# A change to a kernel

A Trainium2 kernel in Tile for eight cores. Each change is traced through the code before it is run; then its result is given, and at the end why.

## The inputs

From the reference program:

~~~python
kernel_name = 'mk_flamingo_gated_d1_seqx_r8_1554b9'
~~~

The reference program's inputs, by name, type and shape, before any split over the cores:

~~~text
x: bfloat16 [64, 64, 256]
ctx_2048: bfloat16 [64, 64, 256]
g_xattn: bfloat16 [1]
g_ffn: bfloat16 [1]
L0_ffn_w_router: bfloat16 [256, 16]
L0_ffn_w_gate: bfloat16 [16, 256, 128]
L0_ffn_w_up: bfloat16 [16, 256, 128]
L0_ffn_w_down: bfloat16 [16, 128, 256]
L0_ffn_w_sh_gate: bfloat16 [256, 704]
L0_ffn_w_sh_up: bfloat16 [256, 704]
L0_ffn_w_sh_down: bfloat16 [704, 256]
L0_ffn_w_sh_expert_gate: bfloat16 [256, 1]
~~~

## The kernel

This version passes the check below. Lines that stand in the diff are not repeated here, as marked.

~~~python
import numpy as np
import ml_dtypes
from concourse import mybir
from concourse.libnrt import (
    PhysicalAddress,
    get_dma_mask_from_physical,
)
BF = mybir.dt.bfloat16
F32 = mybir.dt.float32
ACTF = mybir.ActivationFunctionType
ALU = mybir.AluOpType
AX = mybir.AxisListType
# ... lines 13 to 23 stand in the diff
    q = p % 64
    k = np.arange(64)
    c[:, 256:320] = np.where(k[None, :] > q[:, None], -200.0, 0.0)
# ... lines 27 to 33 stand in the diff
    out = outs[0][:, :, :]
# ... lines 35 to 47 stand in the diff
        cc = es.enter_context(
            tc.collective(
                replica_groups=[list(range(8))], shared_outs=[land[:]], sems=3
            )
# ... lines 52 to 72 stand in the diff
            in_=ins["L0_ffn_w_router"].rearrange("(p k) e -> p k e", k=2),
        )
        nc.sync.dma_start(
            out=wr[:, :, 16:17],
            in_=ins["L0_ffn_w_sh_expert_gate"].rearrange("(p k) e -> p k e", k=2),
        )
        wg = cp.tile([128, 16, 2, 128], BF, name="wg")
        wu = cp.tile([128, 16, 2, 128], BF, name="wu")
        wd = cp.tile([128, 16, 256], BF, name="wd")
        wsg = cp.tile([128, 2, 768], BF, name="wsg")
        wsu = cp.tile([128, 2, 768], BF, name="wsu")
        wsd = cp.tile([128, 6, 256], BF, name="wsd")
        gv = ins["L0_ffn_w_gate"].rearrange("e (p k) f -> p e k f", k=2)
        uv = ins["L0_ffn_w_up"].rearrange("e (p k) f -> p e k f", k=2)
        dv = ins["L0_ffn_w_down"].rearrange("e f h -> f e h")
        wsdv = ins["L0_ffn_w_sh_down"]
        for c in range(4):
            s = slice(4 * c, 4 * c + 4)
            nc.sync.dma_start(out=wg[:, s], in_=gv[:, s])
            nc.sync.dma_start(out=wu[:, s], in_=uv[:, s])
        nc.sync.dma_start(
            out=wsg[:, :, 0:704],
            in_=ins["L0_ffn_w_sh_gate"].rearrange("(p k) f -> p k f", k=2),
        )
        nc.sync.dma_start(
            out=wsu[:, :, 0:704],
            in_=ins["L0_ffn_w_sh_up"].rearrange("(p k) f -> p k f", k=2),
        )
        for c in range(2):
            s = slice(8 * c, 8 * c + 8)
            nc.sync.dma_start(out=wd[:, s], in_=dv[:, s])
        nc.sync.dma_start(
# ... lines 105 to 114 stand in the diff
        nc.scalar.activation(warm[:], mhalf[:], ACTF.Exp)
        vd = cp.tile([128, 8, 8, 2, 17], BF, name="vd")
        nc.gpsimd.memset(vd[:], 0.0)
        for d in range(2):
            ps = slice(64 * d, 64 * d + 64)
            nc.gpsimd.memset(vd[ps, :, :, d, 16:17], 1.0)
        nc.vector.memset(wsg[:, :, 704:768], 0.0)
        nc.vector.memset(wsu[:, :, 704:768], 0.0)
        nc.vector.memset(wsd[64:128, 5, :], 0.0)
        hm32 = cp.tile([128, 4], F32, name="hm32")
# ... lines 125 to 371 stand in the diff
        for ep in range(8):
            groups.append([(wg[:, e], wu[:, e], wd[:, e, :], e) for e in (2 * ep, 2 * ep + 1)])
        for sp in range(3):
            grp = []
            for s in (2 * sp, 2 * sp + 1):
                fs = slice(128 * s, 128 * s + 128)
# ... lines 378 to 429 stand in the diff
                rank = arm.logical % 8
                base = arm.logical - rank
                if rank != 0:
                    ph = logical_to_phys(base, arm.node_id_4)
                    pa = PhysicalAddress.from_phys(ph, node_id=arm.node_id_4)
                    cc.remote_dma(
                        land[:, rank, ts, :],
                        ob[:, ts, :],
                        remote_sem=cc.sems[idx],
                        pid=pa.pnc,
                        routing_id=pa.rid,
                        dma_engine_mask=get_dma_mask_from_physical(arm.pa.phys, ph),
                    )
                else:
                    if idx == 0:
                        cc.wait_entry_barrier(synchronizes=[land[:]])
                    total = 0
                    for r in range(1, 8):
                        ps = logical_to_phys(base + r, arm.node_id_4)
                        total += bin(
                            get_dma_mask_from_physical(ps, arm.pa.phys)
                        ).count("1")
                    nc.sync.dma_start(out=outv[:, 0, ts, :], in_=ob[:, ts, :])
                    cc.wait_inc(cc.sems[idx], total, acquire=[land[:, :, ts, :]])
                    if n == 1:
                        nc.sync.dma_start(
                            out=outv[:, 1:8, t0, :], in_=land[:, 1:8, t0, :]
                        )
                    else:
                        for t in range(t0, t0 + n):
# ... lines 460 to 512 stand in the diff
    from concourse.libnrt import logical_to_physical_core_id
    return logical_to_physical_core_id(lg, node, trn_type="TRN2")
~~~

## The check

Each version is built for the chip and then run in the instruction-level simulator with its race detector on. The run must end, and the outputs must be finite and agree with the reference within bounds. A version can fail by a data race, a semaphore race, a deadlock, NaN or inf, wrong values, a read of memory that it has not written, or a refusal by the build. The simulator fills memory that was never written with NaN and refuses most reads of bytes that still belong to an earlier tile. Tile gives a tile its slot at its first write; tiles of one tag take their slots in the order in which the code first writes them, while other ready work may be reordered; a deadlock over slots is found when the kernel is built. The race detector takes semaphore waits and drains, with what follows from them, as order. Queue order serves between TensorE's matmuls and transposes, except in the row-tile case below; on another engine it does not order a compute instruction's write after an earlier compute instruction's read, whatever the distance. It also counts as data races, when nothing orders them, two engines on one PSUM bank and 32-partition quadrant, reads included; two matmuls from different row tiles of one tiling mode into one bank and quadrant; and two Pool instructions in which different Q7 cores both read or both write the same 16 partitions, the cores being counted from each operand's start partition. A wait on an engine's compute instruction covers its earlier compute instructions. Most reads of SBUF or PSUM bytes last written under another tensor's name are refused, padding included.

## Change 1, to the kernel above

~~~diff
--- before.py
+++ after.py
@@ -13,11 +13,34 @@
 ENG = mybir.EngineType
 NT = 4
 NH = 2
+ORDER = """
+tm0 bn0 bn1 kt0 sm0 ag0 ag1 kT0@a bn3 sm1 eps0 km0@v kt1 pw1_0 kt3 kT1@a kT3@a bn2 kt2
+ap1_0 km3@g kT2@a ag2 ag3 qt0 ap1_1 eps1 qT0@a km1@v qt1 ss0 qT1@a tt0 mxa0 ss1 pw1_1
+tgx mxb0 V3 ap1_3 nt0 tgf mxa1 sm3 V0 nm0@a qt3 ts0 mxb1 qT3@a V1 ss3 ex0 ap1_2 km2@g
+nt1 qt2 mxa3 tm1 nm1@a tt1 qT2@a mxb3 ts1 av0 ex1 sm2 rc0 nt3 V2 ss2 mu0 nm3@a tm3 mxa2
+ad0@g av1 tt3 rc1 ts3 b2_0 tm2 mu1 ex3 tt2 mxb2 ad1@g g2_0 nt2 e2_0 b2_1 av3 pw0 nm2@a
+g2_1 rc3 ts2 e2_1 l2_0 pw1 ex2 mu3 ht0 l2_1 ad3@g hc0@v ht1 av2 hc1@v b2_3 lo0 gu0_8 rc2
+g2_3 lc0@v mu2 e2_3 ad2@g gu0_0 si0_8 pw3 b2_2 a1_0_8 gu0_6 si0_0 g2_2 l2_3 e2_2 a1_0_0
+lo1 gu0_4 pw2 si0_6 lc1@a l2_2 R0_5 R0_1 gu0_7 a1_0_6 si0_4 R0_2 R0_3 a1_0_4 R0_6@g ht2
+R0_4 gu0_9 si0_7 R0_8 hc2@v R0_7 a1_0_7 lo2 ht3 si0_9 gu0_10 R0_9 hc3@v lc2@a R0_10
+a1_0_9 lo3 gu1_2 R0_11 si0_10 R0_16 lc3@v R0_12 R1_1 R1_5 R0_13 R1_3 a1_0_10 R0_14@g
+R1_4 gu1_8 si1_2 R1_8 R1_2 R1_16 R0_15 R1_6@g a1_1_2 gu1_9 si1_8 R0_17 R1_9 R1_7 R1_10
+a1_1_8 gu1_1 si1_9 R1_11 R1_12 a1_1_9 cp0 gu1_5 si1_1 R1_13 R1_14@g ct0@a a1_1_1 gu1_3
+si1_5 R1_15 R1_17 a1_1_5 gu1_6 si1_3 a1_1_3 gu1_10 si1_6 a1_1_6 gu0_5 si1_10 a1_1_10
+gu0_1 si0_5 a2_0_0@g a1_0_5 gu0_2 si0_1 a2_0_4@g a1_0_1 gu1_7 si0_2 a2_0_1@g a1_0_2 cp1
+accB0 gu0_3 si1_7 a2_0_6@v a2_0_7@g a2_0_5@v a1_1_7 gu1_0 si0_3 ct1@v a2_0_2@g a2_0_10@v
+a2_0_9@v accA dn0_1 si1_0 a1_0_3 dn0_4 a1_1_0 a2_0_3@g dn0_6 a2_0_8@v dn0_0 dn0_9 dn0_5
+dn0_7 dn0_10 dn0_8 a2_1_1@v a2_1_0@g dn0_2 dn1_0_1 dn0_3 a2_1_3@v a2_1_2@g dn1_0_0 finA
+dn1_0_3 gu1_4 a2_1_7@v a2_1_9@g a2_1_6@v a2_1_10@v dn1_0_7 si1_4 dn1_0_6 a2_1_8@v
+a2_1_5@g dn1_0_2 dn1_0_9 a1_1_4 dn1_0_10 dn1_0_8 a2_1_4@g accB1 dn1_1_1 dn1_1_8 dn1_0_5
+dn1_1_5 dn1_1_7 dn1_0_4 dn1_1_4 finB0 dn1_1_3 dn1_1_10 dn1_1_9 dn1_1_2 dn1_1_6 dn1_1_0
+finB1
+"""
 def input_shard_spec():
     b = ("core_a", "core_b", "hbm")
     return {"x": (b, None, None), "ctx_2048": (b, None, None)}
 def _consts():
-    c = np.zeros((128, 340), np.float32)
+    c = np.zeros((128, 404), np.float32)
     c[:, 0:128] = np.eye(128)
     c[:, 128:256] = 200.0 * np.eye(128)
     p = np.arange(128)
@@ -27,7 +50,13 @@
     for j in range(4):
         c[:, 320 + j] = ((p % 64) // 16 == j).astype(np.float32)
     c[:, 324:340] = np.arange(16)[None, :]
+    c[:, 340:404] = np.where(q[:, None] > k[None, :], -200.0, 0.0)
     return c.astype(ml_dtypes.bfloat16)
+def _selectors():
+    c = np.zeros((128, 8, 64), np.float32)
+    for r in range(2):
+        c[64 * r + np.arange(8), np.arange(8), :] = 1.0
+    return c.reshape(128, 512).astype(ml_dtypes.bfloat16)
 def kernel(tc, ins, outs):
     nc = tc.nc
     ins = {k: v[tuple(slice(None) for _ in v.shape)] for k, v in ins.items()}
@@ -35,13 +64,14 @@
     x = ins["x"].flatten_outer_dims()
     ctx = ins["ctx_2048"].flatten_outer_dims()
     consts = nc.inline_tensor(_consts(), name="attn_consts")
+    selectors = nc.inline_tensor(_selectors(), name="attn_selectors")
     from contextlib import ExitStack
     with ExitStack() as es:
         cp = es.enter_context(tc.sbuf_pool(name="const", bufs=1))
-        wp = es.enter_context(tc.sbuf_pool(name="work", bufs=3))
-        ap_ = es.enter_context(tc.sbuf_pool(name="act", bufs=4))
-        a1p = es.enter_context(tc.sbuf_pool(name="act1", bufs=12))
-        a2p = es.enter_context(tc.sbuf_pool(name="act2", bufs=14))
+        wp = es.enter_context(tc.sbuf_pool(name="work", bufs=4))
+        ap_ = es.enter_context(tc.sbuf_pool(name="act", bufs=6))
+        a1p = es.enter_context(tc.sbuf_pool(name="act1", bufs=22))
+        a2p = es.enter_context(tc.sbuf_pool(name="act2", bufs=22))
         ps_sc = es.enter_context(tc.psum_pool(name="ps_sc", bufs=3))
         ps_w = es.enter_context(tc.psum_pool(name="ps_w", bufs=2))
         land = cp.tile([128, 8, NT, 256], BF, name="land")
@@ -52,21 +82,24 @@
         )
         xt = cp.tile([128, NT, 256], BF, name="xt")
         kt_in = cp.tile([128, NT, 256], BF, name="kt_in")
-        cst = cp.tile([128, 340], BF, name="cst")
+        cst = cp.tile([128, 404], BF, name="cst")
         xv = x.rearrange("(t p) d -> p t d", p=128)
         cv = ctx.rearrange("(t p) d -> p t d", p=128)
+        nc.scalar.dma_start(out=cst[:], in_=consts[:, :])
         nc.sync.dma_start(out=xt[:, 0:2, :], in_=xv[:, 0:2, :])
-        nc.scalar.dma_start(out=cst[:], in_=consts[:, :])
         nc.sync.dma_start(out=kt_in[:, 0:2, :], in_=cv[:, 0:2, :])
         nc.sync.dma_start(out=xt[:, 2:4, :], in_=xv[:, 2:4, :])
         nc.sync.dma_start(out=kt_in[:, 2:4, :], in_=cv[:, 2:4, :])
         vraw = cp.tile([128, 8, 256], BF, name="vraw")
         cb_v = ctx.rearrange("(b k) d -> k b d", k=64)
         for d in range(2):
-            nc.scalar.dma_start(out=vraw[64 * d : 64 * d + 64, :, :], in_=cb_v)
+            nc.sync.dma_start(out=vraw[64 * d : 64 * d + 64, :, :], in_=cb_v)
+        sel = cp.tile([128, 8, 64], BF, name="sel")
+        nc.scalar.dma_start(out=sel[:].rearrange("p a k -> p (a k)"), in_=selectors[:, :])
         gx = cp.tile([128, 1], BF, name="gx")
         gf = cp.tile([128, 1], BF, name="gf")
         nc.sync.dma_start(out=gx[:], in_=ins["g_xattn"].unsqueeze(0).to_broadcast([128, 1]))
+        nc.sync.dma_start(out=gf[:], in_=ins["g_ffn"].unsqueeze(0).to_broadcast([128, 1]))
         wr = cp.tile([128, 2, 17], BF, name="wr")
         nc.sync.dma_start(
             out=wr[:, :, 0:16],
@@ -105,10 +138,12 @@
             out=wsd[:, 0:5, :], in_=wsdv[0:640, :].rearrange("(t p) h -> p t h", p=128)
         )
         nc.sync.dma_start(out=wsd[0:64, 5, :], in_=wsdv[640:704, :])
-        nc.sync.dma_start(out=gf[:], in_=ins["g_ffn"].unsqueeze(0).to_broadcast([128, 1]))
         ident = cst[:, 0:128]
         ident200 = cst[:, 128:256]
         maskneg = cst[:, 256:320]
+        masknegT = cst[:, 340:404]
+        zz = cp.tile([128, 512], BF, name="zz")
+        nc.vector.memset(zz[:], 0.0)
         mhalf = cp.tile([128, 2], F32, name="mhalf")
         nc.vector.memset(mhalf[:], -0.5)
         warm = cp.tile([128, 2], F32, name="warm")
@@ -125,247 +160,370 @@
         nc.vector.tensor_copy(hm32[:], cst[:, 320:324])
         iota = cp.tile([128, 16], F32, name="iota")
         nc.gpsimd.tensor_copy(iota[:], cst[:, 324:340])
-        def build_v(b2):
-            bs = slice(2 * b2, 2 * b2 + 2)
-            for d in range(2):
-                ps = slice(64 * d, 64 * d + 64)
-                nc.gpsimd.tensor_copy(
-                    vd[ps, bs, :, d, 0:16],
-                    vraw[ps, bs, :].rearrange("p b (m d e) -> p b m d e", d=2, e=16)[
-                        :, :, :, d, :
-                    ],
-                )
         tgx = cp.tile([128, 1], F32, name="tgx")
         tgf = cp.tile([128, 1], F32, name="tgf")
         x1 = cp.tile([128, NT, 256], F32, name="x1")
         hT = cp.tile([128, NH, 2, 256], BF, name="hT")
         lg = cp.tile([128, NT, 17], F32, name="lg")
-        def moments(src, mv, var):
-            st = wp.tile([128, 6], F32, name="st")
-            nc.vector.bn_stats(st[:], src)
-            nc.vector.bn_aggr(mv, st[:])
-            nc.vector.tensor_scalar(var, mv[:, 1:2], 1e-5, None, ALU.add)
-        st_ = [dict() for _ in range(NT)]
-        def ln1(t0):
-            mv = wp.tile([128, 2, 2], F32, name="mva")
-            rs = wp.tile([128, 2], F32, name="rsa")
-            for i in range(2):
-                moments(xt[:, t0 + i, :], mv[:, i], rs[:, i : i + 1])
-            nc.gpsimd.tensor_tensor(rs[:], rs[:], mhalf[:], ALU.pow)
-            for i in range(2):
-                hn = wp.tile([128, 256], BF, name="hn")
-                nc.gpsimd.tensor_scalar(
-                    hn[:],
-                    xt[:, t0 + i, :],
+        nmxs = [cp.tile([128, 2, 64], BF, name=f"nmx{t}") for t in range(NT)]
+        for t in range(NT):
+            (nc.vector if t < 2 else nc.gpsimd).memset(nmxs[t][:], 0.0)
+        cb = [cp.tile([128, 17, 256], BF, name=f"cb{h}") for h in range(NH)]
+        V, P, A = nc.vector, nc.gpsimd, nc.scalar
+        step = {}
+        T = {}
+        def on(*names):
+            def reg(f):
+                for n in names:
+                    step[n] = f
+                return f
+            return reg
+        def copy(eng, dst, src):
+            if eng is A:
+                A.copy(dst, src)
+            else:
+                eng.tensor_copy(dst, src)
+        def attention(t):
+            h, i = t // 2, t % 2
+            qsl = [slice(0, 64), slice(64, 128)]
+            @on(f"bn{t}")
+            def _(e):
+                if ("st", h) not in T:
+                    T["st", h] = wp.tile([128, 2, 6], F32, name="sta")
+                    T["mv", h] = wp.tile([128, 2, 2], F32, name="mva")
+                    T["rs", h] = wp.tile([128, 2], F32, name="rsa")
+                V.bn_stats(T["st", h][:, i], xt[:, t, :])
+            @on(f"ag{t}")
+            def _(e):
+                V.bn_aggr(T["mv", h][:, i], T["st", h][:, i])
+            if i == 1:
+                @on(f"eps{h}")
+                def _(e):
+                    V.tensor_scalar(T["rs", h][:], T["mv", h][:, :, 1], 1e-5, None, ALU.add)
+                @on(f"pw1_{h}")
+                def _(e):
+                    P.tensor_tensor(T["rs", h][:], T["rs", h][:], mhalf[:], ALU.pow)
+            @on(f"kt{t}")
+            def _(e):
+                T["kps", t] = ps_w.tile([128, 2, 128], BF, name="kps", tag="w")
+                for g in range(2):
+                    nc.tensor.transpose(
+                        T["kps", t][:, g, :], kt_in[:, t, 128 * g : 128 * g + 128], ident
+                    )
+            @on(f"kT{t}")
+            def _(e):
+                T["kT", t] = wp.tile([128, 2, 128], BF, name="kT")
+                copy(e, T["kT", t][:], T["kps", t][:])
+            @on(f"km{t}")
+            def _(e):
+                kT = T["kT", t]
+                km = T["km", t] = wp.tile([128, 4, 2, 128], BF, name="km")
+                if e is V:
+                    for j in range(4):
+                        V.tensor_scalar(km[:, j], kT[:], hm32[:, j : j + 1], None, ALU.mult)
+                else:
+                    e.tensor_tensor(
+                        km[:].rearrange("p j g k -> p j (g k)"),
+                        kT[:]
+                        .rearrange("p g k -> p (g k)")
+                        .unsqueeze(1)
+                        .to_broadcast([128, 4, 256]),
+                        cst[:, 320:324].unsqueeze(2).to_broadcast([128, 4, 256]),
+                        ALU.mult,
+                    )
+            @on(f"ap1_{t}")
+            def _(e):
+                mv, rs = T["mv", h], T["rs", h]
+                T["hn", t] = wp.tile([128, 256], BF, name="hn")
+                V.tensor_scalar(
+                    T["hn", t][:],
+                    xt[:, t, :],
                     mv[:, i, 0:1],
                     rs[:, i : i + 1],
                     ALU.subtract,
                     ALU.mult,
                 )
-                st_[t0 + i].update(hn=hn)
-        def s0k(t):
-            kps = ps_w.tile([128, 2, 128], BF, name="kps", tag="w")
-            for g in range(2):
-                nc.tensor.transpose(
-                    kps[:, g, :], kt_in[:, t, 128 * g : 128 * g + 128], ident
-                )
-            kT = wp.tile([128, 2, 128], BF, name="kT")
-            nc.scalar.copy(kT[:], kps[:])
-            km = wp.tile([128, 4, 2, 128], BF, name="km")
-            for j in range(4):
-                nc.vector.tensor_scalar(
-                    km[:, j], kT[:], hm32[:, j : j + 1], None, ALU.mult
-                )
-            st_[t].update(km=km)
-        def s0q(t):
-            hn = st_[t]["hn"]
-            qps = ps_w.tile([128, 2, 128], BF, name="qps", tag="w")
-            for g in range(2):
-                nc.tensor.transpose(
-                    qps[:, g, :], hn[:, 128 * g : 128 * g + 128], ident
-                )
-            qT = wp.tile([128, 2, 128], BF, name="qT")
-            nc.scalar.copy(qT[:], qps[:])
-            st_[t].update(qT=qT)
-        def s1(t):
-            km, qT = st_[t]["km"], st_[t]["qT"]
-            sc = ps_sc.tile([128, 2, 2, 4, 64], F32, name="sc", tag="sc")
-            for r in range(2):
-                nc.tensor.matmul(
-                    sc[:, r].rearrange("p a b k -> p (a b) k"),
-                    ident200,
-                    maskneg.unsqueeze(1).to_broadcast([128, 8, 64]),
-                    start=True,
-                    stop=True,
-                )
-            for b in range(2):
-                qs = slice(64 * b, 64 * b + 64)
+            @on(f"qt{t}")
+            def _(e):
+                T["qps", t] = ps_w.tile([128, 2, 128], BF, name="qps", tag="w")
                 for g in range(2):
+                    nc.tensor.transpose(
+                        T["qps", t][:, g, :], T["hn", t][:, 128 * g : 128 * g + 128], ident
+                    )
+            @on(f"qT{t}")
+            def _(e):
+                T["qT", t] = wp.tile([128, 2, 128], BF, name="qT")
+                copy(e, T["qT", t][:], T["qps", t][:])
+            def mask(dst, m):
+                for c in qsl:
                     for r in range(2):
-                        rs_ = slice(64 * r, 64 * r + 64)
                         nc.tensor.matmul(
-                            sc[qs, r, g],
-                            qT[rs_, g, qs],
-                            km[rs_, :, g, qs],
-                            start=False,
+                            dst[c, r],
+                            ident200[qsl[r], qsl[r]],
+                            m[qsl[r]].unsqueeze(1).to_broadcast([64, 8, 64]),
+                            start=True,
                             stop=True,
                             skip_group_check=True,
                         )
-            nmx = wp.tile([128, 16], BF, name="nmx")
-            nc.vector.tensor_reduce(
-                nmx[:],
-                sc[:].rearrange("p r a b k -> p (r a b) k"),
-                AX.X,
-                ALU.max,
-                negate=True,
-            )
-            nps = ps_w.tile([16, 128], BF, name="nps", tag="w")
-            nc.tensor.transpose(nps[:], nmx[:], ident)
-            nmT = wp.tile([16, 128], BF, name="nmT")
-            nc.vector.tensor_copy(nmT[:], nps[:])
-            for r in range(2):
-                nc.tensor.matmul(
-                    sc[:, r].rearrange("p a b k -> p (a b) k"),
-                    nmT[:],
-                    cst[0:16, 8 * r : 8 * r + 8].unsqueeze(2).to_broadcast([16, 8, 64]),
-                    start=False,
-                    stop=True,
-                    skip_group_check=True,
-                )
-            pe = wp.tile([128, 2, 2, 2, 128], BF, name="pe")
-            nc.scalar.activation(
-                pe[:].rearrange("p r a b k -> p (r a b k)"),
-                sc[:].rearrange("p r a b k -> p (r a b k)"),
-                ACTF.Exp,
-                scale=0.25,
-            )
-            st_[t].update(pe=pe)
-        def s2(t):
-            pe = st_[t]["pe"]
-            pps = ps_w.tile([128, 8, 128], BF, name="pps", tag="w")
-            for g in range(2):
+            @on(f"sm{t}")
+            def _(e):
+                T["sc", t] = ps_sc.tile([128, 2, 2, 4, 64], F32, name="sc", tag="sc")
+                mask(T["sc", t][:].rearrange("p r a b k -> p r (a b) k"), maskneg)
+            @on(f"ss{t}")
+            def _(e):
+                km, qT, sc = T["km", t], T["qT", t], T["sc", t]
+                for g in range(2):
+                    for b in range(2):
+                        for r in range(2):
+                            nc.tensor.matmul(
+                                sc[qsl[b], r, g],
+                                qT[qsl[r], g, qsl[b]],
+                                km[qsl[r], :, g, qsl[b]],
+                                start=False,
+                                stop=True,
+                                skip_group_check=True,
+                            )
+            def row_max(r):
+                V.tensor_reduce(
+                    nmxs[t][:, r, 0:8],
+                    T["sc", t][:, r].rearrange("p a b k -> p (a b) k"),
+                    AX.X,
+                    ALU.max,
+                    negate=True,
+                )
+            on(f"mxa{t}")(lambda e: row_max(0))
+            on(f"mxb{t}")(lambda e: row_max(1))
+            @on(f"nt{t}")
+            def _(e):
+                T["nps", t] = ps_w.tile([128, 128], BF, name="nps", tag="w")
+                nc.tensor.transpose(
+                    T["nps", t][:], nmxs[t][:].rearrange("p r a -> p (r a)"), ident
+                )
+            @on(f"nm{t}")
+            def _(e):
+                T["nmT", t] = wp.tile([128, 128], BF, name="nmT")
+                copy(e, T["nmT", t][:], T["nps", t][:])
+            @on(f"tm{t}")
+            def _(e):
+                T["sct", t] = ps_sc.tile([128, 2, 2, 2, 2, 64], F32, name="sct", tag="sc")
+                mask(T["sct", t][:].rearrange("p r g j b q -> p r (g j b) q"), masknegT)
+            @on(f"tt{t}")
+            def _(e):
+                km, qT, sct = T["km", t], T["qT", t], T["sct", t]
+                for g in range(2):
+                    for b in range(2):
+                        for jp in range(2):
+                            for d in range(2):
+                                for r in range(2):
+                                    nc.tensor.matmul(
+                                        sct[qsl[d], r, g, jp, b],
+                                        km[qsl[r], 2 * jp + d, g, qsl[b]],
+                                        qT[qsl[r], g, qsl[b]],
+                                        start=False,
+                                        stop=True,
+                                        skip_group_check=True,
+                                    )
+            @on(f"ts{t}")
+            def _(e):
+                nmT, sct = T["nmT", t], T["sct", t]
+                for g in range(2):
+                    for jp in range(2):
+                        for d in range(2):
+                            for r in range(2):
+                                nc.tensor.matmul(
+                                    sct[qsl[d], r, g, jp].rearrange("p b q -> p (b q)"),
+                                    sel[qsl[r], 4 * g + 2 * jp + d, :],
+                                    nmT[qsl[r], :],
+                                    start=False,
+                                    stop=True,
+                                    skip_group_check=True,
+                                )
+            @on(f"ex{t}")
+            def _(e):
+                T["pT", t] = wp.tile([128, 2, 2, 2, 128], BF, name="pT")
+                A.activation(
+                    T["pT", t][:].rearrange("p r g j q -> p (r g j q)"),
+                    T["sct", t][:].rearrange("p r g j b q -> p (r g j b q)"),
+                    ACTF.Exp,
+                    scale=0.25,
+                )
+            @on(f"V{t}")
+            def _(e):
+                bs = slice(2 * t, 2 * t + 2)
+                for d in range(2):
+                    P.tensor_copy(
+                        vd[qsl[d], bs, :, d, 0:16],
+                        vraw[qsl[d], bs, :].rearrange(
+                            "p b (m d e) -> p b m d e", d=2, e=16
+                        )[:, :, :, d, :],
+                    )
+            @on(f"av{t}")
+            def _(e):
+                pT = T["pT", t]
+                av = T["av", t] = ps_w.tile([128, 16, 17], F32, name="av", tag="w")
                 for r in range(2):
-                    for jp in range(2):
-                        nc.tensor.transpose(
-                            pps[:, 4 * g + 2 * r + jp, :], pe[:, r, g, jp, :], ident
-                        )
-            pT = wp.tile([128, 8, 128], BF, name="pT")
-            nc.scalar.copy(pT[:], pps[:])
-            av = ps_w.tile([128, 16, 17], F32, name="av", tag="w")
-            for m in range(8):
-                for b in range(2):
-                    qs = slice(64 * b, 64 * b + 64)
+                    for g in range(2):
+                        for jp in range(2):
+                            m = 4 * g + 2 * r + jp
+                            for b in range(2):
+                                nc.tensor.matmul(
+                                    av[qsl[b], 2 * m : 2 * m + 2, :].rearrange(
+                                        "p a e -> p (a e)"
+                                    ),
+                                    pT[:, r, g, jp, qsl[b]],
+                                    vd[:, 2 * t + b, m].rearrange("p a e -> p (a e)"),
+                                    start=True,
+                                    stop=True,
+                                )
+            @on(f"rc{t}")
+            def _(e):
+                T["rsum", t] = wp.tile([128, 16], F32, name="rsum")
+                V.reciprocal(T["rsum", t][:], T["av", t][:, :, 16])
+            @on(f"mu{t}")
+            def _(e):
+                V.scalar_tensor_tensor(
+                    x1[:, t].rearrange("p (h e) -> p h e", e=16),
+                    T["av", t][:, :, 0:16],
+                    tgx[:, 0:1],
+                    T["rsum", t][:].unsqueeze(2).to_broadcast([128, 16, 16]),
+                    ALU.mult,
+                    ALU.mult,
+                )
+            @on(f"ad{t}")
+            def _(e):
+                e.tensor_tensor(x1[:, t], x1[:, t], xt[:, t], ALU.add)
+            @on(f"b2_{t}")
+            def _(e):
+                T["st2", t] = wp.tile([128, 6], F32, name="stb")
+                V.bn_stats(T["st2", t][:], x1[:, t])
+            @on(f"g2_{t}")
+            def _(e):
+                T["mv2", t] = wp.tile([128, 2], F32, name="mvb")
+                V.bn_aggr(T["mv2", t][:], T["st2", t][:])
+            @on(f"e2_{t}")
+            def _(e):
+                T["rs2", t] = wp.tile([128, 1], F32, name="rsb")
+                V.tensor_scalar(T["rs2", t][:], T["mv2", t][:, 1:2], 1e-5, None, ALU.add)
+            @on(f"pw{t}")
+            def _(e):
+                P.tensor_tensor(T["rs2", t][:], T["rs2", t][:], mhalf[:, 0:1], ALU.pow)
+            @on(f"l2_{t}")
+            def _(e):
+                T["h2", t] = wp.tile([128, 256], BF, name="h2")
+                V.tensor_scalar(
+                    T["h2", t][:],
+                    x1[:, t],
+                    T["mv2", t][:, 0:1],
+                    T["rs2", t][:, 0:1],
+                    ALU.subtract,
+                    ALU.mult,
+                )
+            @on(f"ht{t}")
+            def _(e):
+                T["hps", t] = ps_w.tile([128, 2, 128], BF, name="hps", tag="w")
+                h2v = T["h2", t][:].rearrange("p (c k) -> p k c", k=2)
+                for k in range(2):
+                    nc.tensor.transpose(T["hps", t][:, k, :], h2v[:, k, :], ident)
+            tsl = slice(128 * i, 128 * i + 128)
+            @on(f"hc{t}")
+            def _(e):
+                copy(e, hT[:, h, :, tsl], T["hps", t][:])
+            @on(f"lo{t}")
+            def _(e):
+                T["lps", t] = ps_w.tile([128, 17], F32, name="lps", tag="w")
+                for k in range(2):
                     nc.tensor.matmul(
-                        av[qs, 2 * m : 2 * m + 2, :].rearrange("p a e -> p (a e)"),
-                        pT[:, m, qs],
-                        vd[:, 2 * t + b, m].rearrange("p a e -> p (a e)"),
-                        start=True,
-                        stop=True,
+                        T["lps", t][:],
+                        hT[:, h, k, tsl],
+                        wr[:, k, :],
+                        start=(k == 0),
+                        stop=(k == 1),
                     )
-            st_[t].update(av=av)
-        def s3(t):
-            av = st_[t]["av"]
-            rsum = wp.tile([128, 16], F32, name="rsum")
-            nc.vector.reciprocal(rsum[:], av[:, :, 16])
-            nc.vector.scalar_tensor_tensor(
-                x1[:, t].rearrange("p (h e) -> p h e", e=16),
-                av[:, :, 0:16],
-                tgx[:, 0:1],
-                rsum[:].unsqueeze(2).to_broadcast([128, 16, 16]),
-                ALU.mult,
-                ALU.mult,
-            )
-            nc.vector.tensor_tensor(x1[:, t], x1[:, t], xt[:, t], ALU.add)
-            h2 = wp.tile([128, 256], BF, name="h2")
-            mv = wp.tile([128, 2], F32, name="mvb")
-            rs = wp.tile([128, 1], F32, name="rsb")
-            moments(x1[:, t], mv[:], rs[:])
-            nc.gpsimd.tensor_tensor(rs[:], rs[:], mhalf[:, 0:1], ALU.pow)
-            nc.vector.tensor_scalar(
-                h2[:], x1[:, t], mv[:, 0:1], rs[:, 0:1], ALU.subtract, ALU.mult
-            )
-            hps = ps_w.tile([128, 2, 128], BF, name="hps", tag="w")
-            h2v = h2[:].rearrange("p (c k) -> p k c", k=2)
-            for k in range(2):
-                nc.tensor.transpose(hps[:, k, :], h2v[:, k, :], ident)
-            nc.vector.tensor_copy(
-                hT[:, t // 2, :, 128 * (t % 2) : 128 * (t % 2) + 128], hps[:]
-            )
-            lps = ps_w.tile([128, 17], F32, name="lps", tag="w")
-            for k in range(2):
-                nc.tensor.matmul(
-                    lps[:],
-                    hT[:, t // 2, k, 128 * (t % 2) : 128 * (t % 2) + 128],
-                    wr[:, k, :],
-                    start=(k == 0),
-                    stop=(k == 1),
-                )
-            nc.vector.tensor_copy(lg[:, t], lps[:])
-        cbs = {}
+            @on(f"lc{t}")
+            def _(e):
+                copy(e, lg[:, t], T["lps", t][:])
+        on("tgx")(lambda e: A.activation(tgx[:], gx[:], ACTF.Tanh))
+        on("tgf")(lambda e: A.activation(tgf[:], gf[:], ACTF.Tanh))
         def routing(h):
-            m8 = wp.tile([128, 2, 8], F32, name="m8")
-            i8 = wp.tile([128, 2, 8], mybir.dt.uint32, name="i8")
-            for i in range(2):
-                nc.vector.max(m8[:, i], lg[:, 2 * h + i, 0:16])
-                nc.vector.max_index(i8[:, i], m8[:, i], lg[:, 2 * h + i, 0:16])
-            w4 = wp.tile([128, 2, 4], F32, name="w4")
-            wn = wp.tile([128, 2, 4], F32, name="wn")
-            nc.vector.tensor_tensor(
-                w4[:], m8[:, :, 0:4], m8[:, :, 0:1].to_broadcast([128, 2, 4]), ALU.subtract
-            )
-            nc.scalar.activation(w4[:], w4[:], ACTF.Tanh, scale=0.5)
-            sg_ = wp.tile([128, 2, 1], F32, name="sg_")
-            nc.scalar.activation(
-                sg_[:], lg[:, 2 * h : 2 * h + 2, 16:17], ACTF.Tanh, scale=0.5
-            )
-            nc.vector.tensor_scalar(wn[:], w4[:], -1.0, 1.0, ALU.mult, ALU.add)
-            nc.vector.reciprocal(wn[:], wn[:])
-            nc.vector.scalar_tensor_tensor(w4[:], w4[:], 1.0, wn[:], ALU.add, ALU.mult)
-            s4 = wp.tile([128, 2], F32, name="s4")
-            nc.vector.tensor_reduce(s4[:], w4[:], AX.X, ALU.add)
-            nc.vector.reciprocal(s4[:], s4[:])
-            nc.vector.tensor_tensor(
-                w4[:], w4[:], s4[:].unsqueeze(2).to_broadcast([128, 2, 4]), ALU.mult
-            )
-            i4 = wp.tile([128, 2, 4], F32, name="i4")
-            nc.vector.tensor_copy(i4[:], i8[:, :, 0:4])
-            oh = wp.tile([128, 2, 4, 16], F32, name="oh")
-            for i in range(2):
-                nc.vector.tensor_tensor(
-                    oh[:, i],
-                    iota[:].unsqueeze(1).to_broadcast([128, 4, 16]),
-                    i4[:, i].unsqueeze(2).to_broadcast([128, 4, 16]),
+            m8 = cp.tile([128, 2, 8], F32, name=f"m8{h}")
+            i8 = cp.tile([128, 2, 8], mybir.dt.uint32, name=f"i8{h}")
+            i4 = cp.tile([128, 2, 4], F32, name=f"i4{h}")
+            w4 = cp.tile([128, 2, 4], F32, name=f"w4{h}")
+            wn = cp.tile([128, 2, 4], F32, name=f"wn{h}")
+            s4 = cp.tile([128, 2], F32, name=f"s4{h}")
+            sg_ = cp.tile([128, 2, 1], F32, name=f"sg{h}")
+            oh = cp.tile([128, 2, 4, 16], F32, name=f"oh{h}")
+            cmb = cp.tile([128, 2, 17], BF, name=f"cmb{h}")
+            cm = cp.tile([128, 2, 16], F32, name=f"cm{h}")
+            cT = cp.tile([17, 256], BF, name=f"cT{h}")
+            ls = slice(2 * h, 2 * h + 2)
+            def max8(e):
+                for i in range(2):
+                    V.max(m8[:, i], lg[:, 2 * h + i, 0:16])
+            def idx8(e):
+                for i in range(2):
+                    V.max_index(i8[:, i], m8[:, i], lg[:, 2 * h + i, 0:16])
+            steps = [
+                max8,
+                idx8,
+                lambda e: V.tensor_tensor(
+                    w4[:],
+                    m8[:, :, 0:4],
+                    m8[:, :, 0:1].to_broadcast([128, 2, 4]),
+                    ALU.subtract,
+                ),
+                lambda e: A.activation(w4[:], w4[:], ACTF.Tanh, scale=0.5),
+                lambda e: A.activation(sg_[:], lg[:, ls, 16:17], ACTF.Tanh, scale=0.5),
+                lambda e: e.tensor_copy(i4[:], i8[:, :, 0:4]),
+                lambda e: V.tensor_tensor(
+                    oh[:],
+                    iota[:].unsqueeze(1).unsqueeze(1).to_broadcast([128, 2, 4, 16]),
+                    i4[:].unsqueeze(3).to_broadcast([128, 2, 4, 16]),
                     ALU.is_equal,
-                )
-                nc.vector.tensor_tensor(
-                    oh[:, i],
-                    oh[:, i],
-                    w4[:, i].unsqueeze(2).to_broadcast([128, 4, 16]),
+                ),
+                lambda e: V.tensor_scalar(wn[:], w4[:], -1.0, 1.0, ALU.mult, ALU.add),
+                lambda e: V.reciprocal(wn[:], wn[:]),
+                lambda e: V.scalar_tensor_tensor(
+                    w4[:], w4[:], 1.0, wn[:], ALU.add, ALU.mult
+                ),
+                lambda e: V.tensor_reduce(s4[:], w4[:], AX.X, ALU.add),
+                lambda e: V.reciprocal(s4[:], s4[:]),
+                lambda e: V.tensor_tensor(
+                    w4[:], w4[:], s4[:].unsqueeze(2).to_broadcast([128, 2, 4]), ALU.mult
+                ),
+                lambda e: e.tensor_tensor(
+                    oh[:],
+                    oh[:],
+                    w4[:].unsqueeze(3).to_broadcast([128, 2, 4, 16]),
                     ALU.mult,
-                )
-            cm = wp.tile([128, 2, 17], F32, name="cm")
-            nc.vector.tensor_reduce(
-                cm[:, :, 0:16], oh[:].rearrange("p i f e -> p i e f"), AX.X, ALU.add
-            )
-            nc.vector.tensor_scalar(
-                cm[:, :, 16:17], sg_[:], 0.5, 0.5, ALU.mult, ALU.add
-            )
-            cmb = wp.tile([128, 2, 17], BF, name="cmb")
-            nc.vector.tensor_copy(cmb[:], cm[:])
-            cps = ps_w.tile([17, 2, 128], BF, name="cps", tag="w")
-            for i in range(2):
-                nc.tensor.transpose(cps[:, i, :], cmb[:, i, :], ident)
-            cT = wp.tile([17, 256], BF, name="cT")
-            nc.vector.tensor_copy(cT[:], cps[:].rearrange("p i q -> p (i q)"))
-            cd = nc.dram_tensor(f"comb_dram{h}", [17, 256], BF)
-            nc.sync.dma_start(out=cd[:, :], in_=cT[:])
-            cb = cp.tile([128, 17, 256], BF, name=f"cb{h}")
-            for e0, e1 in ((0, 4), (4, 10), (10, 17)):
-                nc.sync.dma_start(
-                    out=cb[:, e0:e1].rearrange("p e q -> p (e q)"),
-                    in_=cd[e0:e1, :].rearrange("e q -> (e q)").partition_broadcast(128),
-                )
-            cbs[h] = cb
+                ),
+                lambda e: V.tensor_reduce(
+                    cm[:], oh[:].rearrange("p i f e -> p i e f"), AX.X, ALU.add
+                ),
+                lambda e: V.tensor_scalar(
+                    cmb[:, :, 16:17], sg_[:], 0.5, 0.5, ALU.mult, ALU.add
+                ),
+                lambda e: V.tensor_copy(cmb[:, :, 0:16], cm[:]),
+            ]
+            for n, f in enumerate(steps):
+                on(f"R{h}_{n + 1}")(f)
+            @on(f"cp{h}")
+            def _(e):
+                T["cps", h] = ps_w.tile([17, 2, 128], BF, name="cps", tag="w")
+                for i in range(2):
+                    nc.tensor.transpose(T["cps", h][:, i, :], cmb[:, i, :], ident)
+            @on(f"ct{h}")
+            def _(e):
+                copy(e, cT[:], T["cps", h][:].rearrange("p i q -> p (i q)"))
+                cd = nc.dram_tensor(f"comb_dram{h}", [17, 256], BF)
+                nc.sync.dma_start(out=cd[:, :], in_=cT[:])
+                for e0, e1 in ((0, 4), (4, 10), (10, 17)):
+                    nc.sync.dma_start(
+                        out=cb[h][:, e0:e1].rearrange("p e q -> p (e q)"),
+                        in_=cd[e0:e1, :]
+                        .rearrange("e q -> (e q)")
+                        .partition_broadcast(128),
+                    )
         ob = cp.tile([128, NT, 256], BF, name="ob")
         outv = out.flatten_outer_dims().rearrange("(r t p) d -> p r t d", r=8, p=128)
         groups = []
@@ -378,52 +536,82 @@
                 grp.append((wsg[:, :, fs], wsu[:, :, fs], wsd[:, s, :], 16))
             groups.append(grp)
         NG = len(groups)
-        def gate_up(h, grp):
-            gu = ps_sc.tile([128, 2, 2, 256], F32, name="gu", tag="sc")
-            for w in range(2):
+        def ffn(h, gi):
+            grp = groups[gi]
+            @on(f"gu{h}_{gi}")
+            def _(e):
+                gu = T["gu", h, gi] = ps_sc.tile([128, 2, 2, 256], F32, name="gu", tag="sc")
+                for w in range(2):
+                    for i in range(2):
+                        for k in range(2):
+                            nc.tensor.matmul(
+                                gu[:, w, i],
+                                grp[i][w][:, k, :],
+                                hT[:, h, k, :],
+                                start=(k == 0),
+                                stop=(k == 1),
+                            )
+            @on(f"si{h}_{gi}")
+            def _(e):
+                T["sg", h, gi] = ap_.tile([128, 2, 256], BF, name="sg")
+                A.activation(T["sg", h, gi][:], T["gu", h, gi][:, 0], ACTF.Silu)
+            @on(f"a1_{h}_{gi}")
+            def _(e):
+                T["a1", h, gi] = a1p.tile([128, 2, 256], BF, name="a1")
+                V.tensor_tensor(
+                    T["a1", h, gi][:], T["gu", h, gi][:, 1], T["sg", h, gi][:], ALU.mult
+                )
+            @on(f"a2_{h}_{gi}")
+            def _(e):
+                T["a2", h, gi] = a2p.tile([128, 2, 256], BF, name="a2")
+                e0 = grp[0][3]
+                if e0 == 16:
+                    c_ = cb[h][:, 16:17, :].to_broadcast([128, 2, 256])
+                else:
+                    c_ = cb[h][:, e0 : e0 + 2, :]
+                e.tensor_tensor(T["a2", h, gi][:], T["a1", h, gi][:], c_, ALU.mult)
+            def down(acc, qs):
+                left[acc] -= 1
                 for i in range(2):
-                    for k in range(2):
+                    for n, q in enumerate(qs):
                         nc.tensor.matmul(
-                            gu[:, w, i],
-                            grp[i][w][:, k, :],
-                            hT[:, h, k, :],
-                            start=(k == 0),
-                            stop=(k == 1),
+                            T[acc][:, n, :],
+                            T["a2", h, gi][:, i, 128 * q : 128 * q + 128],
+                            grp[i][2],
+                            start=(left[acc] == NG - 1 and i == 0 and n == 0),
+                            stop=(left[acc] == 0 and i == 1),
+                            skip_group_check=True,
                         )
-            sg = ap_.tile([128, 2, 256], BF, name="sg")
-            a1 = a1p.tile([128, 2, 256], BF, name="a1")
-            nc.scalar.activation(sg[:], gu[:, 0], ACTF.Silu)
-            nc.vector.tensor_tensor(a1[:], gu[:, 1], sg[:], ALU.mult)
-            return a1
-        def combine(h, grp, a1, eng):
-            a2 = a2p.tile([128, 2, 256], BF, name="a2")
-            e0 = grp[0][3]
-            if e0 == 16:
-                c_ = cbs[h][:, 16:17, :].to_broadcast([128, 2, 256])
+            if h == 0:
+                on(f"dn0_{gi}")(lambda e: down("accA", (0, 1)))
             else:
-                c_ = cbs[h][:, e0 : e0 + 2, :]
-            eng.tensor_tensor(a2[:], a1[:], c_, ALU.mult)
-            return a2
-        def down(acc, h, grp, a2, qs, first, last):
-            for i in range(2):
-                for q in qs:
-                    nc.tensor.matmul(
-                        acc[:, 2 * h + q, :],
-                        a2[:, i, 128 * q : 128 * q + 128],
-                        grp[i][2],
-                        start=(first and i == 0 and q == qs[0]),
-                        stop=(last and i == 1),
-                        skip_group_check=True,
-                    )
-        def finish_tiles(acc, t0, n):
-            nc.vector.scalar_tensor_tensor(
-                ob[:, t0 : t0 + n, :],
-                acc[:, t0 : t0 + n, :],
-                tgf[:, 0:1],
-                x1[:, t0 : t0 + n, :],
-                ALU.mult,
-                ALU.add,
-            )
+                on(f"dn1_0_{gi}")(lambda e: down("accB0", (0,)))
+                on(f"dn1_1_{gi}")(lambda e: down("accB1", (1,)))
+        left = {}
+        def accumulator(acc, t0, n):
+            left[acc] = NG
+            @on(acc)
+            def _(e):
+                T[acc] = ps_w.tile([128, n, 256], F32, name=acc, tag="w")
+            @on("fin" + acc[3:])
+            def _(e):
+                V.scalar_tensor_tensor(
+                    ob[:, t0 : t0 + n, :],
+                    T[acc][:],
+                    tgf[:, 0:1],
+                    x1[:, t0 : t0 + n, :],
+                    ALU.mult,
+                    ALU.add,
+                )
+        for t in range(NT):
+            attention(t)
+        for h in range(NH):
+            routing(h)
+            for gi in range(NG):
+                ffn(h, gi)
+        accumulator("accA", 0, 2)
+        accumulator("accB0", 2, 1)
+        accumulator("accB1", 3, 1)
         def send(idx, t0, n):
             ts = slice(t0, t0 + n)
             for arm in tc.SwitchCoreId([ENG.Pool, ENG.SP]):
@@ -460,53 +648,17 @@
                             nc.sync.dma_start(
                                 out=outv[:, 1:8, t, :], in_=land[:, 1:8, t, :]
                             )
-        s0k(0)
-        s0k(1)
-        ln1(0)
-        s0q(0)
-        s0q(1)
-        s1(0)
-        s1(1)
-        nc.scalar.activation(tgx[:], gx[:], ACTF.Tanh)
-        s0k(2)
-        s0k(3)
-        build_v(0)
-        ln1(2)
-        s0q(2)
-        s0q(3)
-        build_v(1)
-        s2(0)
-        s2(1)
-        s1(2)
-        s3(0)
-        s3(1)
-        s1(3)
-        build_v(2)
-        build_v(3)
-        nc.scalar.activation(tgf[:], gf[:], ACTF.Tanh)
-        routing(0)
-        s2(2)
-        s2(3)
-        s3(2)
-        s3(3)
-        routing(1)
-        acc = ps_sc.tile([128, NT, 256], F32, name="acc", tag="sc")
-        for gi, grp in enumerate(groups):
-            a1 = gate_up(0, grp)
-            a2 = combine(0, grp, a1, nc.gpsimd)
-            down(acc, 0, grp, a2, (0, 1), gi == 0, gi == NG - 1)
-        finish_tiles(acc, 0, 2)
+        engines = {"a": A, "v": V, "g": P}
+        with tc.manual_schedule(
+            engines={ENG.PE, ENG.Activation, ENG.DVE, ENG.Pool}
+        ):
+            dm = ps_w.tile([128, 512], F32, name="dm", tag="w")
+            for _ in range(6):
+                nc.tensor.matmul(dm[:], zz[:, 0:128], zz[:], start=True, stop=True)
+            for word in ORDER.split():
+                name, _, eng = word.partition("@")
+                step[name](engines.get(eng))
         send(0, 0, 2)
-        a2s = []
-        for gi, grp in enumerate(groups):
-            a1 = gate_up(1, grp)
-            a2 = combine(1, grp, a1, nc.vector if gi % 3 == 1 else nc.gpsimd)
-            down(acc, 1, grp, a2, (0,), gi == 0, gi == NG - 1)
-            a2s.append(a2)
-        finish_tiles(acc, 2, 1)
-        for gi, grp in enumerate(groups):
-            down(acc, 1, grp, a2s[gi], (1,), False, gi == NG - 1)
-        finish_tiles(acc, 3, 1)
         send(1, 2, 1)
         send(2, 3, 1)
 def logical_to_phys(lg, node):
~~~

### Trace

1. Hunks in order.
   - `ORDER`: a printed issue list. `_consts` grows 340→404 columns (`masknegT`), and `_selectors` gives [128,512].
   - Pools: `work` 3→4, `act` 6, `act1` 22, `act2` 22. PSUM pools keep `ps_sc` bufs=3 and `ps_w` bufs=2.
   - DMAs: `cst` moves ahead, `vraw` goes to sync, `sel` is new, `gf` is earlier. `zz` is memset.
   - Attention: `nmxs`, row-tiled masks, transposed scores `sct`, exp straight into `pT`, no `pps`.
   - Routing and FFN become steps; the accumulators `accA`, `accB0`, `accB1` move from tag `sc` to tag `w`.
   - Tail: a manual order for PE, Activation, DVE and Pool, six dummy matmuls into `dm`, then three sends.

2. PSUM size. `sc`, `sct` and `gu` are 1024 fp32 = 4 KiB, two banks each; three slots make 6 banks. `accA` is [128,2,256] F32 = 2 KiB, and `dm` is 512 fp32 = 2 KiB, one bank; two slots make 2. The total is 8 of 8.

3. Do matmuls of different row tiles meet in one bank and quadrant? `mask` uses `ident200[qsl[r], qsl[r]]`, row tile r, and writes `dst[c, r]`. In `sc` [128,2,2,4,64], index r strides 512 fp32, so r=0 is bank 0 and r=1 is bank 1. `ss` writes `sc[qsl[b], r, g]` from `qT[qsl[r]]`; `tt` writes `sct[qsl[d], r, ...]` from `km[qsl[r]]`; `ts` writes the same r from `sel[qsl[r]]`. Row tile always equals bank, and slots keep that alignment. `av` contracts all 128 rows. Closed by the r index.

4. Written bits. The Trainium skill says a starting matmul clears the whole bank over the quadrants it writes. For c=0, r=0, `mask` covers 64 partitions and 8*64=512 columns, the full bank; c=1 takes the other two quadrants. Later writes use `start=False` and add onto set bits. In `down`, the first call leaves `left`=10=NG-1, so only i=0, n=0 starts; n=1 of `accA` finds clear bits and overwrites, and later calls add. Each accumulator is called 11 times, and the last leaves 0. The sums are whole.

5. Are the transposed scores the same numbers? `masknegT` at partition key, column query is -200 where key > query; times 200 gives -40000, the transpose of `maskneg`. `row_max(r)` puts minus the maximum for index 4g+j at `nmxs[t][:, r, 0:8]`; the transpose puts it on partition 64r+4g+j. `sel[64r+a, a, :]`=1, and `ts` picks a=4g+2jp+d, the head that `tt` took as `km[..., 2*jp+d, g, ...]`. The query column 64b+q agrees with `(b q)`. In `av`, m=4g+2r+jp, so head 2m+d = 8g+4r+2jp+d, matching `vd`'s block d and kT's row 128g+64r+16j. Rounding the maximum to bf16 cancels, since column 16 of `av` sums the same exponentials. Values agree.

6. Never-written bytes. `nt` transposes all 128 columns of `nmxs[t]`; 0:8 come from the reductions, the rest from the memset. `sel` is written whole by its DMA. `cmb` gets column 16 from `R_16` and 0:16 from `R_17`, both before `cp`. `zz` is memset. Columns 340:404 come with the widened `cst` DMA.

7. Does any step precede its producer? Spot runs: ag0, ag1, eps0, pw1_0, ap1_0, qt0, qT0, ss0 stand in that order. nm0 precedes ts0, ts0 precedes ex0, and V0 and ex0 precede av0. For t=2: km2@g, qT2, ss2, mxa2, mxb2, nt2, nm2, ts2, ex2, av2. Routing 0: lc0, lc1, then 5,1,2,3,6,4,8,7,9,10,11,16,12,13,14,15,17, cp0, ct0. Routing 1 starts after lc3 and takes 2 before 6, 6 before 7. hc3 precedes gu1_2. All 22 gu, si, a1 and a2 names appear; dn0 has 11 and finA follows; dn1_0 ends with dn1_0_4 before finB0; dn1_1 ends with dn1_1_0 before finB1. Steps using `e` without a default (`R_6`, `R_14`, `ad`, `a2`, `km` and the `copy` steps) all carry an engine suffix.

8. Slots of tag `w`: does a new tile need a reader ordered later? Writes run dm, kt0, kt1, kt3, kt2, qt0, qt1, nt0, qt3, nt1, qt2, av0, nt3, av1, nt2, av3, ht0, ht1, av2, lo0, lo1, ht2, lo2, ht3, lo3, cp0, cp1. Each has the reader of the tile two back before it: kT0 before kt3, nm1 before av0, rc0/mu0 before av1, rc3/mu3 before ht1, lc2 before lo3. `accB0` is named before `accA`, yet `dn0_1` writes first: `accA` takes cp0's slot after ct0, `accB0` takes cp1's after ct1, and `accB1` comes after finA.

9. Slots of tag `sc`. tm0, sm0, sm1 fill three. At sm3, `sct` 0 still waits for ex0, which needs ts0, later on TensorE. A fixed rotation would lock up there. But `sc` 0 is finished at mxb0, earlier than sm3. The old kernel held `acc` in this tag while 21 of the 22 `gu` tiles passed through the other two slots, so slots come from whatever is free. Then tm1 follows mxb1 and ex0; at tm2, sc2, sct3 and sct2 are three live. At gu0_7, gu0_6, gu0_4 and gu0_7 are three; afterwards two or three. No cycle.

10. Bank conflicts between engines. `si` reads gu's w=0, exactly bank 0, while TensorE may write w=1, bank 1; `a1` reads bank 1 after both. `mxa` and `mxb` follow all of `ss`. The manual order fixes issue order; nothing printed removes Tile's own semaphores.

11. Operand legality. Pool gets km2/km3, `ad`, `R_6`, `R_14`, `V`: all SBUF. Copies out of PSUM go to `@a` or `@v` only. DVE instructions take one PSUM tensor each. Pool partition-64 operands occur only in the `vd` fill, on the same slices as before, and Tile tracks the memsets beneath them.

12. SBUF grows by about 10 KiB for a1 and 8 for a2, plus about 4 for `work`, `act` and small tiles; a rough total near 170 KiB stays well under 208. The sends keep index order, with the entry barrier at idx 0, and `ob` is finished per send.

13. Weighing: no fault followed through. The riskiest new access is sm3 taking an `sc` slot while `sct` 0 is open, closed by mxb0 preceding it and the free-pool behaviour. Next are the row-tiled writes, closed by r choosing the bank. The forecast is a pass, with some doubt left for unseen builder behaviour around the manual order.

Verdict before the run: it passes the check (chance of passing: 83 in 100).

### Result

The version passed the check.

## Why change 1 passed

A near version read memory that it had not written, or went out of bounds:

~~~text
concourse.bass_interp.WorkerFailure: Worker process crashed during simulation: 1 (exit code 1), 2 (exit code 1), 3 (exit code 1), 4 (exit code 1), 5 (exit code 1), 6 (exit code 1), 7 (exit code 1), 8 (exit code 1)
Worker 1 raised RuntimeError: Attempt to read data for sbuf tensor sta_271 (id: 69) accessed memory that's uninitialized
(The other workers' errors are in this exception's `raised`, and on stderr.)
~~~

From that version to this one:

~~~diff
--- before.py
+++ after.py
@@ -189,5 +189,5 @@
             @on(f"bn{t}")
             def _(e):
-                if i == 0 or ("st", h) not in T:
+                if ("st", h) not in T:
                     T["st", h] = wp.tile([128, 2, 6], F32, name="sta")
                     T["mv", h] = wp.tile([128, 2, 2], F32, name="mva")
~~~

The place that the near version breaks is the shared LayerNorm statistics tile under an issue order that is not numeric. `ORDER` issues `bn3` before `bn2`, then `ag2` and `ag3`.

Both `bn` steps of half h=1 must write one tile: `V.bn_stats(T["st", h][:, i], xt[:, t, :])`. `bn3` (i=1) fills `[:, 1]` and `bn2` (i=0) fills `[:, 0]`. The guard `if ("st", h) not in T:` allocates at whichever comes first, here `bn3`. `bn2` finds the key and reuses the tile, so `ag3` reads written bytes.

The near version's `if i == 0 or ("st", h) not in T:` allocates at `bn3` and again at `bn2`, rebinding `T["st", h]`. `bn2` then writes only `[:, 0]` of a fresh tile, `ag2` is satisfied, and `ag3` reads the unwritten `[:, 1]`. That matches the message's uninitialized read of `sta_271`. The message names the tile, not the reader; in the printed code only the `ag` steps read `T["st", h]`, and of these only `ag3` meets unwritten bytes. Half 0 runs `bn0` before `bn1` and is sound under either guard.

The rule comes from the code and the message: the dictionary holds only the last tile bound, and the simulator refuses most reads of bytes never written. The row tiles stay apart because index `r` chooses both row tile and bank.

On a chip. No chip run of this version is shown, and a pass in the simulator leaves that open.

The trace in hindsight. The forecast was right. Some details are inexact, without effect on the verdict. Step 9 says that after `gu0_7` two or three `sc` tiles are live; by the printed order it is two at each later `gu`, and at `gu1_4` only one. Step 11's list of Pool work leaves out the `pw1` and `pw` steps and the `a2` steps marked `@g`, whose operands are in SBUF too.

The trace nevertheless did not examine the place the near version breaks. Step 6 lists tiles that could be unwritten and omits `sta`. Step 7's spot run begins at `ag0` and never tests `bn3` before `bn2`, so the guard that keeps the statistics tile single was not read. Steps 2, 3, 4, 8 and 9 closed the PSUM risks with numbers that recount: 8 banks, 11 calls per accumulator, two `w` slots and three `sc` slots.

Step 9 inferred slot choice from the old `acc` beside the `gu` tiles. The result settles for the build that `sm3` gets its slot. It also settles step 13's doubt about the builder's behaviour around the manual order, and bears out step 10's reading that no needed wait is dropped, as far as the simulator's detector goes.

To carry over. When steps are issued from a printed order and share a tile allocated on first use, check for each shared tile which step comes first and that the allocation guard cannot rebind it before all its readers have run.
